# Pacing of the per-edge key/value row gathers on the GpSimd queue in the gated-attention sweep

A Trainium2 kernel in raw Bass, reviewed for correctness before it was run.

## The reference

~~~python
import numpy as np
import jax
import jax.numpy as jnp
def _softmax(x, axis=-1):
    return jax.nn.softmax(x, axis=axis)
def _gelu(x):
    return jax.nn.gelu(x, approximate=True)
def _silu(x):
    return jax.nn.silu(x)
def _sigmoid(x):
    return jax.nn.sigmoid(x)
def _layernorm(x, axis=-1, eps=1e-05):
    m = jnp.mean(x, axis=axis, keepdims=True)
    v = jnp.var(x, axis=axis, keepdims=True)
    return (x - m) / jnp.sqrt(v + eps)
def _scatter_add(tgt, idx, src, axis=0):
    return tgt.at[idx].add(src)
def _segment_sum(src, seg, n):
    return jax.ops.segment_sum(src, seg, n)
kernel_name = 'mk_gnn_resnorm_d4_gnn_r32_1ccc1c'
def setup_inputs(seed: int=0):
    np.random.seed(seed)
    _w = jnp.asarray
    def _rec_inputs():
        import jax
        import jax.numpy as jnp
        _gk = jax.random.key(seed)
        x = -0.0005121 + 1.001 * jax.random.normal(jax.random.fold_in(_gk, 1), (3125, 64), jnp.float32)
        src = jax.random.randint(jax.random.fold_in(_gk, 2), (100000,), 0, 3125, jnp.int32)
        dst = jax.random.randint(jax.random.fold_in(_gk, 3), (100000,), 0, 3125, jnp.int32)
        _o = jnp.argsort(dst, stable=True)
        src = src[_o]
        dst = dst[_o]
        edge_attr_2 = -0.000414295 + 0.999828 * jax.random.normal(jax.random.fold_in(_gk, 12), (100000, 2), jnp.float32)
        edge_attr_64 = -8.16379e-05 + 0.999858 * jax.random.normal(jax.random.fold_in(_gk, 13), (100000, 64), jnp.float32)
        return (x, src, dst, edge_attr_2, edge_attr_64)
    x, src, dst, edge_attr_2, edge_attr_64 = _rec_inputs()
    def _L0_gnn_setup():
        import jax, jax.numpy as jnp
        import numpy as np
        N = 50000
        EG = 50000
        IN = 64
        OUT = 64
        H = 4
        D = OUT // H
        key = jax.random.key(seed)
        ks = jax.random.split(key, 12)
        s = 1.0 / np.sqrt(IN)
        return {'x': jax.random.normal(ks[0], (N, IN), jnp.float32), 'edge_attr': jax.random.normal(ks[1], (EG, IN), jnp.float32), 'edge_index': jax.random.randint(ks[2], (2, EG), 0, N, jnp.int32), 'Wq': jax.random.uniform(ks[3], (OUT, IN), jnp.float32, -s, s), 'bq': jax.random.uniform(ks[4], (OUT,), jnp.float32, -s, s), 'Wk': jax.random.uniform(ks[5], (OUT, IN), jnp.float32, -s, s), 'bk': jax.random.uniform(ks[6], (OUT,), jnp.float32, -s, s), 'We': jax.random.uniform(ks[7], (OUT, IN), jnp.float32, -s, s), 'be': jax.random.uniform(ks[8], (OUT,), jnp.float32, -s, s), 'Wv': jax.random.uniform(ks[9], (OUT, IN), jnp.float32, -s, s), 'bv': jax.random.uniform(ks[10], (OUT,), jnp.float32, -s, s)}
    _L0_gnn_all = _L0_gnn_setup()
    _L0_gnn_in = {k: v for k, v in _L0_gnn_all.items() if k in ('Wq', 'bq', 'Wk', 'bk', 'We', 'be', 'Wv', 'bv')}
    del _L0_gnn_all
    def _L1_gnn_setup():
        import jax, jax.numpy as jnp
        import numpy as np
        NUM_NODES = 3125
        EMBED_DIM = 64
        NUM_LAYERS = 3
        NUM_EDGES = 100000
        def _lightgcn_embedding(emb, edge_index):
            n = emb.shape[0]
            src, dst = (edge_index[0], edge_index[1])
            deg = jax.ops.segment_sum(jnp.ones(src.shape[0], dtype=emb.dtype), dst, num_segments=n)
            deg_inv_sqrt = jnp.where(deg > 0, jax.lax.rsqrt(jnp.maximum(deg, 1.0)), 0.0)
            w = deg_inv_sqrt[src] * deg_inv_sqrt[dst]
            x = emb
            out = emb
            for _ in range(NUM_LAYERS):
                x = jax.ops.segment_sum(w[:, None] * x[src], dst, num_segments=n)
                out = out + x
            return out / (NUM_LAYERS + 1)
        key = jax.random.key(seed)
        k_emb, k_edge = jax.random.split(key)
        emb = jax.random.normal(k_emb, (NUM_NODES, EMBED_DIM), dtype=jnp.float32) * 0.1
        edge_index = jax.random.randint(k_edge, (2, NUM_EDGES), 0, NUM_NODES, dtype=jnp.int64)
        return {'emb': emb, 'edge_index': edge_index}
    _L1_gnn_all = _L1_gnn_setup()
    _L1_gnn_in = {k: v for k, v in _L1_gnn_all.items() if k in ()}
    del _L1_gnn_all
    def _L2_gnn_setup():
        import jax, jax.numpy as jnp
        import numpy as np
        N_NODES = 3125
        N_EDGES = 100000
        DIM = 64
        key = jax.random.key(seed)
        k1, k2, k3, k4 = jax.random.split(key, 4)
        features = jax.random.normal(k1, (N_NODES, DIM), dtype=jnp.float32)
        attn_w = jax.random.normal(k2, (2 * DIM,), dtype=jnp.float32) / np.sqrt(2 * DIM)
        src = jax.random.randint(k3, (N_EDGES,), 0, N_NODES, dtype=jnp.int32)
        dst = jax.random.randint(k4, (N_EDGES,), 0, N_NODES, dtype=jnp.int32)
        return {'features': features, 'attn_w': attn_w, 'src': src, 'dst': dst}
    _L2_gnn_all = _L2_gnn_setup()
    _L2_gnn_in = {k: v for k, v in _L2_gnn_all.items() if k in ('attn_w',)}
    del _L2_gnn_all
    def _L3_gnn_setup():
        import jax, jax.numpy as jnp
        import numpy as np
        K = 3
        SLOPE = 0.01
        N_NODES = 50000
        N_EDGES = 25000
        D_IN = 64
        D_OUT = 64
        E_DIM = 2
        def _moments(z_e, Wm_list):
            moms = [z_e]
            mu = z_e.mean(axis=0, keepdims=True)
            for k in range(2, K + 1):
                mk = jnp.mean((z_e - mu) ** k, axis=0)
                mk = jnp.sign(mk) * jnp.abs(mk) ** (1.0 / k)
                moms.append(mk @ Wm_list[k - 2].T)
            return moms
        key = jax.random.key(seed)
        ks = jax.random.split(key, 10)
        s = 0.1
        return {'h': jax.random.normal(ks[0], (N_NODES, D_IN), dtype=jnp.float32), 'e': jax.random.normal(ks[1], (N_EDGES, E_DIM), dtype=jnp.float32), 'src': jax.random.randint(ks[2], (N_EDGES,), 0, N_NODES), 'dst': jax.random.randint(ks[3], (N_EDGES,), 0, N_NODES), 'W_fc': jax.random.normal(ks[4], (D_OUT, D_IN), dtype=jnp.float32) * s, 'W_attn': jax.random.normal(ks[5], (1, 2 * D_OUT * K + E_DIM), dtype=jnp.float32) * s, 'W_edge': jax.random.normal(ks[6], (E_DIM, E_DIM), dtype=jnp.float32) * s, 'W_e2n': jax.random.normal(ks[7], (D_OUT, E_DIM), dtype=jnp.float32) * s, 'W_m1': jax.random.normal(ks[8], (D_OUT, D_OUT), dtype=jnp.float32) * s, 'W_m2': jax.random.normal(ks[9], (D_OUT, D_OUT), dtype=jnp.float32) * s}
    _L3_gnn_all = _L3_gnn_setup()
    _L3_gnn_in = {k: v for k, v in _L3_gnn_all.items() if k in ('W_fc', 'W_attn', 'W_edge', 'W_e2n', 'W_m1', 'W_m2')}
    del _L3_gnn_all
    return {'x': x, 'src': src, 'dst': dst, 'edge_attr_2': edge_attr_2, 'edge_attr_64': edge_attr_64, 'L0_gnn_Wq': _L0_gnn_in['Wq'], 'L0_gnn_bq': _L0_gnn_in['bq'], 'L0_gnn_Wk': _L0_gnn_in['Wk'], 'L0_gnn_bk': _L0_gnn_in['bk'], 'L0_gnn_We': _L0_gnn_in['We'], 'L0_gnn_be': _L0_gnn_in['be'], 'L0_gnn_Wv': _L0_gnn_in['Wv'], 'L0_gnn_bv': _L0_gnn_in['bv'], 'L2_gnn_attn_w': _L2_gnn_in['attn_w'], 'L3_gnn_W_fc': _L3_gnn_in['W_fc'], 'L3_gnn_W_attn': _L3_gnn_in['W_attn'], 'L3_gnn_W_edge': _L3_gnn_in['W_edge'], 'L3_gnn_W_e2n': _L3_gnn_in['W_e2n'], 'L3_gnn_W_m1': _L3_gnn_in['W_m1'], 'L3_gnn_W_m2': _L3_gnn_in['W_m2']}
def reference(x, src, dst, edge_attr_2, edge_attr_64, L0_gnn_Wq, L0_gnn_bq, L0_gnn_Wk, L0_gnn_bk, L0_gnn_We, L0_gnn_be, L0_gnn_Wv, L0_gnn_bv, L2_gnn_attn_w, L3_gnn_W_fc, L3_gnn_W_attn, L3_gnn_W_edge, L3_gnn_W_e2n, L3_gnn_W_m1, L3_gnn_W_m2):
    import jax
    import jax.numpy as jnp
    def _L0_gnn_ref(x, edge_attr, edge_index, Wq, bq, Wk, bk, We, be, Wv, bv):
        import jax, jax.numpy as jnp
        import numpy as np
        N = 50000
        EG = 50000
        IN = 64
        OUT = 64
        H = 4
        D = OUT // H
        n = x.shape[0]
        Qh = (x @ Wq.T + bq).reshape(n, H, D)
        Kh = (x @ Wk.T + bk).reshape(n, H, D)
        Vh = (x @ Wv.T + bv).reshape(n, H, D)
        Ee = (edge_attr @ We.T + be).reshape(-1, H, D)
        src = edge_index[0]
        dst = edge_index[1]
        score = (Kh[src] * Qh[dst] * (1.0 / np.sqrt(D)) * Ee).sum(-1)
        score = jnp.exp(jnp.clip(score, -5.0, 5.0))
        msg = Vh[src] * score[..., None]
        wV = jax.ops.segment_sum(msg, dst, num_segments=n)
        return wV.reshape(n, H * D)
    def _L1_gnn_ref(emb, edge_index):
        import jax, jax.numpy as jnp
        import numpy as np
        NUM_NODES = 3125
        EMBED_DIM = 64
        NUM_LAYERS = 3
        NUM_EDGES = 100000
        def _lightgcn_embedding(emb, edge_index):
            n = emb.shape[0]
            src, dst = (edge_index[0], edge_index[1])
            deg = jax.ops.segment_sum(jnp.ones(src.shape[0], dtype=emb.dtype), dst, num_segments=n)
            deg_inv_sqrt = jnp.where(deg > 0, jax.lax.rsqrt(jnp.maximum(deg, 1.0)), 0.0)
            w = deg_inv_sqrt[src] * deg_inv_sqrt[dst]
            x = emb
            out = emb
            for _ in range(NUM_LAYERS):
                x = jax.ops.segment_sum(w[:, None] * x[src], dst, num_segments=n)
                out = out + x
            return out / (NUM_LAYERS + 1)
        return _lightgcn_embedding(emb, edge_index)
    def _L2_gnn_ref(features, attn_w, src, dst):
        import jax, jax.numpy as jnp
        import numpy as np
        N_NODES = 3125
        N_EDGES = 100000
        DIM = 64
        n = features.shape[0]
        d = features.shape[1]
        a_src, a_dst = (attn_w[:d], attn_w[d:])
        s_src = features @ a_src
        s_dst = features @ a_dst
        e = jax.nn.leaky_relu(s_src[src] + s_dst[dst], negative_slope=0.01)
        emax = jax.ops.segment_max(e, dst, num_segments=n)
        ee = jnp.exp(e - emax[dst])
        denom = jax.ops.segment_sum(ee, dst, num_segments=n)
        alpha = ee / denom[dst]
        h = jax.ops.segment_sum(alpha[:, None] * features[src], dst, num_segments=n)
        return jax.nn.elu(h)
    def _L3_gnn_ref(h, e, src, dst, W_fc, W_attn, W_edge, W_e2n, W_m1, W_m2):
        import jax, jax.numpy as jnp
        import numpy as np
        K = 3
        SLOPE = 0.01
        N_NODES = 50000
        N_EDGES = 25000
        D_IN = 64
        D_OUT = 64
        E_DIM = 2
        def _moments(z_e, Wm_list):
            moms = [z_e]
            mu = z_e.mean(axis=0, keepdims=True)
            for k in range(2, K + 1):
                mk = jnp.mean((z_e - mu) ** k, axis=0)
                mk = jnp.sign(mk) * jnp.abs(mk) ** (1.0 / k)
                moms.append(mk @ Wm_list[k - 2].T)
            return moms
        N = h.shape[0]
        D = W_fc.shape[0]
        z = h @ W_fc.T
        z_src = z[src]
        z_dst = z[dst]
        ex = e @ W_edge.T
        wm = [W_m1, W_m2]
        src_m = _moments(z_src, wm)
        dst_m = _moments(z_dst, wm)
        wa = W_attn[0]
        blk = [wa[i * D:(i + 1) * D] for i in range(2 * K)]
        w_e = wa[2 * K * D:]
        a = z_src @ blk[0] + z_dst @ blk[K] + ex @ w_e
        for k in range(1, K):
            a = a + src_m[k] @ blk[k] + dst_m[k] @ blk[K + k]
        att = jnp.where(a > 0, a, SLOPE * a)
        m = jax.ops.segment_max(att, dst, num_segments=N)
        expv = jnp.exp(att - m[dst])
        denom = jax.ops.segment_sum(expv, dst, num_segments=N)
        w = expv / denom[dst]
        ez = ex @ W_e2n.T
        msg = w[:, None] * (z_src + ez)
        return jax.ops.segment_sum(msg, dst, num_segments=N)
    edge_index = jnp.stack([src, dst])
    x = _layernorm(x + _L0_gnn_ref(x, edge_attr_64, edge_index, L0_gnn_Wq, L0_gnn_bq, L0_gnn_Wk, L0_gnn_bk, L0_gnn_We, L0_gnn_be, L0_gnn_Wv, L0_gnn_bv), axis=-1)
    x = _layernorm(x + _L1_gnn_ref(x, edge_index), axis=-1)
    x = _layernorm(x + _L2_gnn_ref(x, L2_gnn_attn_w, src, dst), axis=-1)
    x = _layernorm(x + _L3_gnn_ref(x, edge_attr_2, src, dst, L3_gnn_W_fc, L3_gnn_W_attn, L3_gnn_W_edge, L3_gnn_W_e2n, L3_gnn_W_m1, L3_gnn_W_m2), axis=-1)
    return x
_drawn_inputs = setup_inputs
def setup_inputs(seed=0):
    import zlib
    import numpy as np
    out = dict(_drawn_inputs(seed))
    spreads = {}
    factors = {'edge_attr_2': 8.0,
     'L0_gnn_bq': 5.915,
     'L0_gnn_bk': 5.269,
     'L0_gnn_be': 5.094,
     'L3_gnn_W_edge': 8.0,
     'L3_gnn_W_e2n': 8.0,
     'L3_gnn_W_m1': 8.0,
     'L3_gnn_W_m2': 55.533,
     'L3_gnn_W_attn': 5.152}
    for name, (base, spread) in spreads.items():
        noise = np.random.default_rng([zlib.crc32(name.encode()), seed]).standard_normal(out[name].shape)
        drawn = base * np.exp(spread * noise) if base else spread * noise
        out[name] = jnp.asarray(drawn.astype(out[name].dtype))
    for name, factor in factors.items():
        out[name] = (out[name] * factor).astype(out[name].dtype)
    return out
~~~

## The kernel before

This version passed the check below.

Parts that the change does not touch are left out, as marked.

~~~python
import numpy as np
import concourse.bass as bass
from concourse import mybir
from contextlib import ExitStack, nullcontext
fp32, i32, u8 = mybir.dt.float32, mybir.dt.int32, mybir.dt.uint8
i8 = mybir.dt.int8
bf16, fp16, fp8 = mybir.dt.bfloat16, mybir.dt.float16, mybir.dt.float8e4
ALU, ACT, AX = mybir.AluOpType, mybir.ActivationFunctionType, mybir.AxisListType
P = 128
N, D, E = 3125, 64, 100000
H, DH = 4, 16
NT = -(-N // P)
NP = NT * P
NL = N - (NT - 1) * P
C = 8
ST = P * C
G = -(-E // ST)
PL = (E - (G - 1) * ST) // C
W = 64
TB = -(-(G * C) // P)
TE = E // P
GT = 2
GG = C // GT
WC = 14
KC = NT * WC
DIV = -(-(1 << 16) // WC)
RS = 4
NS = 2
IT = G // NS
BF = 3
NONE = 1.0e6
TL = G * C
UT = 16
TW = 6
QT, QW = 4, 20
UW = 88
KH = NT * TW
ND = 24
NU = -(-TL // UT)
LAST = -(-E // P) - (NU - 1) * UT
SLOTS = 7
LOW_RING = 8
PS = 4
MISS = 2 * UT + UT // QT
SPREAD = 60.0
EA_AT = 96
FEW = 1.0e5
EDGE = 2.0
FP8_ONE = EDGE * 2.0 ** -9
HOP_SCALE = 4096.0
U_SPREAD = 7.0
V_DEPTH = 60.0
PART_SCALE = 4096.0
FAR = -1.0e30
LOW = -1.0e20
EPS = 1e-5
RT = 7
KW = 5 * P
NK = NP // KW
MT = 4
assert G % NS == 0 and (E - (G - 1) * ST) % C == 0
def build(nc, x, src, dst, edge_attr_2, edge_attr_64, Wq, bq, Wk, bk, We, be, Wv, bv,
          attn_w, W_fc, W_attn, W_edge, W_e2n, W_m1, W_m2, out):
    ctx = ExitStack()
    with ctx:
        def sb(name, shape, dt=fp32):
            return ctx.enter_context(nc.sbuf_tensor(name, shape, dt))
        def sem(name):
            return ctx.enter_context(nc.semaphore(name))
        def dram(name, shape, dt=fp32):
            return nc.dram_tensor(name, shape, dt, kind="Internal").ap()
        def short_sem(name):
            return nc.alloc_semaphore(name=name)
# ... lines 74 to 150 left out
        bank = [ctx.enter_context(nc.psum_tensor(f"bank{i}", [P, 512], fp32)) for i in range(8)]
# ... lines 152 to 155 left out
        def sb(name, shape, dt=fp32):
            return holder[0].enter_context(nc.sbuf_tensor(name, shape, dt))
# ... lines 158 to 311 left out
                dve.drain()
                nc.vector.tensor_copy(hi_f, lo_r)
                dve.drain().then_inc(s_rows, 1)
                dve.wait_ge(s_tiles, 1)
                rest = G * C - 4 * P
                for into, (b0, b1) in ((tile_lo, (0, 1)), (tile_hi, (2, 5)), (tile_rel0, (6, 7))):
                    flat = into[:, :, :].rearrange("p a b -> p (a b)")
                    nc.vector.tensor_copy(flat[:, 0:4 * P], bank[b0][:, :])
                    nc.vector.tensor_copy(flat[:, 4 * P:G * C], bank[b1][:, 0:rest])
                nc.vector.tensor_copy(tile_dst[:, 0:4 * P], bank[6][:, :])
                nc.vector.tensor_copy(tile_dst[:, 4 * P:TL], bank[7][:, 0:rest])
                dve.drain().then_inc(s_flat, 1)
                nc.vector.tensor_reduce(lowest[:, 0:G * GG], tile_rel0[:, :, :], AX.X, ALU.min)
                dve.drain().then_inc(s_base, 1)
                dve.wait_ge(s_edges, 32)
                nc.vector.tensor_copy(dst_rel0[:, :, :], dst_i[:, :, :])
                dve.wait_ge(s_basec, 1)
                nc.vector.tensor_reduce(lowest_col[:, :], bank[0][:, :].rearrange("p (k e) -> p k e", k=4), AX.X, ALU.min)
                dve.drain()
                for k in range(4):
                    nc.vector.tensor_scalar(lowest_diag[:, k, :], ident[:, :], lowest_col[:, k:k + 1], None, ALU.mult)
                dve.drain().then_inc(s_bdiag, 1)
                dve.wait_ge(s_brep, 1)
                nc.vector.tensor_copy(group_base[:, :], bank[1][:, :])
                dve.drain()
                groups = group_base[:, 0:G * GG]
                nc.vector.tensor_reduce(super_base[:, :], groups.rearrange("p (g q) -> p g q", q=GG), AX.X, ALU.min)
                nc.vector.tensor_tensor(tile_rel0[:, :, :], tile_rel0[:, :, :], bc(groups, 2, GT), ALU.subtract)
                nc.vector.tensor_copy(base0[:, :, 1:1 + GG], group_base[0:1, 0:G * GG].rearrange("p (g q) -> p g q", q=GG))
                dve.drain()
                nc.vector.tensor_copy(base0[:, :, 0], super_base[0:1, :])
                nc.vector.tensor_tensor(dst_rel0[:, :, :], dst_rel0[:, :, :], bc(super_base[:, :], 2, C), ALU.subtract)
                nc.vector.scalar_tensor_tensor(tile_rel[:, :, :], tile_rel0[:, :, :], NONE / 10, tile_rel0[:, :, :], ALU.is_lt, ALU.mult)
                dve.drain()
                nc.vector.tensor_reduce(span[:, 2:3], dst_rel0[:, 0:G - 1, :], AX.XY, ALU.max)
                nc.vector.tensor_reduce(span[0:PL, 3:4], dst_rel0[0:PL, G - 1, :], AX.X, ALU.max)
                nc.vector.tensor_reduce(span[:, 1:2], tile_rel[:, :, :], AX.XY, ALU.max)
                dve.drain()
                nc.vector.tensor_reduce(span[:, 0:1], span[:, 2:4], AX.X, ALU.max)
                dve.drain().then_inc(s_sp, 1)
                dve.wait_ge(s_spt, 1)
                nc.vector.tensor_reduce(sweeps_f[:, 0:2], bank[2][0:1, 0:2 * P].rearrange("a (k e) -> a k e", k=2), AX.X, ALU.max)
                dve.drain()
                nc.vector.tensor_scalar(sweeps_f[:, 1:2], sweeps_f[:, 1:2], float(DIV), None, ALU.mult)
                dve.drain()
                nc.vector.tensor_copy(sweeps_i[:, 2:4], sweeps_f[:, 0:2])
                dve.drain()
                nc.vector.tensor_scalar(sweeps_i[:, 4:5], sweeps_i[:, 2:3], W.bit_length() - 1, None, ALU.arith_shift_right)
                nc.vector.tensor_scalar(sweeps_i[:, 5:6], sweeps_i[:, 3:4], 16, None, ALU.arith_shift_right)
                dve.drain()
                nc.vector.tensor_copy(sweeps_f[:, 0:2], sweeps_i[:, 4:6])
                dve.drain()
                nc.vector.tensor_tensor(sweeps_f[:, 2:3], sweeps_f[:, 0:1], sweeps_f[:, 1:2], ALU.max)
                dve.drain()
                nc.vector.tensor_scalar(sweeps_i[:, 0:1], sweeps_f[:, 0:1], 1.0, None, ALU.add)
                nc.vector.tensor_scalar(sweeps_i[:, 1:2], sweeps_f[:, 2:3], 1.0, None, ALU.add)
                nc.vector.tensor_scalar(tile_hiw[:, :, :], tile_hi[:, :, :], float(WC), 1.0, ALU.mult, ALU.add)
            @block.tensor
            def _(pe):
                def turn_x(k):
                    if k >= 2:
                        pe.wait_ge(s_copied, k - 1)
                    for j, t in enumerate(XT0[k]):
                        last = nc.tensor.transpose(bank[3 + k % 2][0:D, j * P:(j + 1) * P], xrow[:, t, :], ident[:, :])
                    last.then_inc(s_turned, 1)
                def multiply(k):
                    if k >= 2:
                        pe.wait_ge(s_taken, k - 1)
                    for j, t in enumerate(MM0[k]):
                        last = nc.tensor.matmul(bank[5 + k % 2][:, j * 3 * D:(j + 1) * 3 * D], xT0[0:D + 1, t * P:(t + 1) * P], wcat[:, :], start=True, stop=True)
                    last.then_inc(s_done, 1)
                pe.wait_ge(s_const, 4)
                pe.wait_ge(s_w, 16 * 9)
                for i in range(3):
                    nc.tensor.transpose(bank[3][0:D, i * D:(i + 1) * D], wrow[:, i, :], ident[0:D, 0:D])
                nc.tensor.transpose(bank[4][:, 0:P], webd_row[:, :], ident[:, :]).then_inc(s_wt, 1)
                pe.wait_ge(s_rows, 1)
                for rows_of, (b0, b1) in ((lo_f, (0, 1)), (hi_f, (2, 5)), (dst_f, (6, 7))):
                    for k in range(TB):
                        last = nc.tensor.transpose(bank[b0 if k < 4 else b1][:, k % 4 * P:(k % 4 + 1) * P], rows_of[:, k, :], ident[:, :])
                last.then_inc(s_tiles, 1)
                pe.wait_ge(s_wcopied, 1)
                pe.wait_ge(s_x, 16)
                pe.wait_ge(s_xtail, 16)
                for k in range(len(XT0)):
                    turn_x(k)
                pe.wait_ge(s_base, 1)
                for k in range(4):
                    last = nc.tensor.transpose(bank[0][:, k * P:(k + 1) * P], lowest[:, k * P:(k + 1) * P], ident[:, :])
                last.then_inc(s_basec, 1)
                pe.wait_ge(s_copied, len(XT0))
                pe.wait_ge(s_ones, 1)
                pe.wait_ge(s_flat, 1)
                for k in range(4):
                    multiply(k)
                pe.wait_ge(s_bdiag, 1)
                for k in range(4):
                    last = nc.tensor.matmul(bank[1][:, k * P:(k + 1) * P], ones[:, :], lowest_diag[:, k, :], start=True, stop=True)
                last.then_inc(s_brep, 1)
                for k in range(4, len(MM0)):
                    multiply(k)
                pe.wait_ge(s_sp, 1)
                nc.tensor.transpose(bank[2][0:1, 0:P], span[:, 0:1], ident[:, :])
                nc.tensor.transpose(bank[2][0:1, P:2 * P], span[:, 1:2], ident[:, :]).then_inc(s_spt, 1)
        starting.close()
        holder[0] = counting
        by_tile = "(t p) f -> p t f"
        def start_sweep(dve, ready, counting=False):
            nc.vector.tensor_scalar(dst_rel[:, :, :], dst_rel[:, :, :], float(-W), None, ALU.add)
            nc.vector.tensor_scalar(base[:, :, 0:1], base[:, :, 0:1], float(W), float(NP), ALU.add, ALU.min)
            if counting:
                nc.vector.tensor_scalar(base[:, :, 1:1 + GG], base[:, :, 1:1 + GG], float(WC), float(NP), ALU.add, ALU.min)
                nc.vector.tensor_scalar(tile_rel[:, :, :], tile_rel[:, :, :], float(-WC), None, ALU.add)
                dve.drain()
                rel = tile_rel[:, :, :].rearrange("p a b -> p (a b)")
                key, far_key = (t[:, :, :].rearrange("p a b -> p (a b)") for t in (tile_key, edge_scratch))
                nc.vector.tensor_tensor(key, rel, tile_hiw[:, :, :].rearrange("p a b -> p (a b)"), ALU.add)
                nc.vector.tensor_scalar(far_key, rel, 0.0, None, ALU.is_ge)
                dve.drain()
                nc.vector.tensor_tensor(key, key, far_key, ALU.mult)
                dve.drain()
                nc.vector.scalar_tensor_tensor(far_key, rel, float(WC), key, ALU.is_lt, ALU.mult)
                dve.drain()
                nc.vector.tensor_scalar(key, far_key, -1.0, None, ALU.add)
            dve.drain()
            nc.vector.tensor_copy(base_i[:, :, :], base[:, :, :])
            dve.drain().then_inc(ready, 1)
        def reset_windows(dve, counting=False):
            nc.vector.tensor_scalar(dst_rel[:, :, :], dst_rel0[:, :, :], float(W), None, ALU.add)
            nc.vector.tensor_scalar(base[:, :, :], base0[:, :, :], float(-W), None, ALU.add)
            if counting:
                nc.vector.tensor_scalar(tile_rel[:, :, :], tile_rel0[:, :, :], float(WC), None, ALU.add)
                dve.drain()
                nc.vector.tensor_scalar(base[:, :, 1:1 + GG], base0[:, :, 1:1 + GG], float(-WC), None, ALU.add)
                nc.vector.memset(base[:, :, 1 + GG:8], 0.0)
            else:
                dve.drain()
                nc.vector.memset(base[:, :, 1:8], 0.0)
            nc.vector.memset(acc[:, :], 0.0)
            dve.drain()
        def forget_rows(pool, rows_in, slot_free, cleared, done):
            pool.wait_ge(slot_free, done)
            pass_on(pool)
            for s, one in enumerate(rows_in):
                nc.gpsimd.inc_swdge_sem([one], [len(range(s, G, len(rows_in))) * C * 16], mode="sub")
            pool.sem_inc(cleared, 1)
        def sweeps(eng, which=0):
            return eng.value_load(sweeps_i[0:1, which:which + 1], min_val=1, max_val=NP // WC + 1)
        def spans(eng, g):
            return nc.values_load_multi_w_load_instructions(
                base_i[0:1, bass.ds(g, 1), 0:1].rearrange("a g k -> a (g k)"), engines=[eng.engine], min_val=0, max_val=NP,
                skip_runtime_bounds_check_because="start_sweep keeps them within 0 and NP")[1][0]
        passed = sem("passed")
        def pass_on(eng):
            eng.sem_inc(passed, 1)
        ea_main = edge_attr_64[0:(G - 1) * ST, :].rearrange("(g p c) f -> g p (c f)", p=P, c=C)
        ea_last = edge_attr_64[(G - 1) * ST:E, :].rearrange("(p c) f -> p (c f)", c=C)
        src_main = src[0:(G - 1) * ST].rearrange("(g p c) -> g p c", p=P, c=C)
        src_last = src[(G - 1) * ST:E].rearrange("(p c) -> p c", c=C)
        def load_idx(sp, g, s, last, into):
            if last:
                sp.dma_start(idx[0:PL, s, :], src_last).then_inc(into, 16)
            else:
                sp.dma_start(idx[:, s, :], src_main[bass.ds(g, 1), :, :].rearrange("g p c -> (g p) c")).then_inc(into, 16)
        gating = ExitStack()
        ctx.enter_context(gating)
        holder[0] = gating
        hotT = sb("hotT", [P, C // 2, P])
        qwin = sb("qwin", [P, RS, 2, D])
        be_parts = sb("be_parts", [BF, C, D], bf16)
        be_rest = sb("be_rest", [BF, 2, D])
        be_part = sb("be_part", [BF, BF, D], bf16)
        ones_b = sb("ones_b", [BF, P], bf16)
        eaT = sb("eaT", [P, C * D])
        prod = sb("prod", [P, C * D])
        msg = sb("msg", [P, C, D + 1])
        hots = sb("hots", [P, 2, C, W])
        def pipelined(eng, front, step):
            front(0, 0, 1)
            with eng.Fori(0, G // RS) as it:
                for s in range(RS):
                    step(it * RS + s, s, it + 1, (it * RS + s + 1, (s + 1) % RS, it + 1 + (s + 1) // RS))
            for g in range(G - G % RS, G):
                step(g, g % RS, g // RS + 1, (g + 1, (g + 1) % RS, (g + 1) // RS + 1) if g + 1 < G else None)
        def each(eng, step):
            with eng.Fori(0, G // RS) as it:
                for s in range(RS):
                    step(it * RS + s, s, it + 1)
            for g in range(G - G % RS, G):
                step(g, g % RS, g // RS + 1)
        def uses(s):
            return len(range(s, G, RS))
        begun = short_sem("a_begun")
        slot_free, idx_in = short_sem("a_slot_free"), [short_sem(f"a_idx{s}") for s in range(RS)]
        ea_in, kv_in = [short_sem(f"a_ea{s}") for s in range(RS)], [short_sem(f"a_kv{s}") for s in range(RS)]
        hot_ok, ea_t, ea_ts, hot_t, hot_ts = short_sem("a_hot"), short_sem("a_eaT"), short_sem("a_eaTs"), short_sem("a_hotT"), short_sem("a_hotTs")
        ee_ok, qd_ok, sc_ok, ex_ok, msg_ok, sum_ok = (short_sem("a_ee"), short_sem("a_qd"), short_sem("a_score"), short_sem("a_exp"), short_sem("a_msg"), short_sem("a_sum"))
        cleared, q_in = short_sem("a_cleared"), short_sem("a_queries")
        key_ok, lo_ok, count_ok, bank_free = short_sem("a_key"), short_sem("a_lo"), short_sem("a_count"), short_sem("a_count_added")
        count_clear = short_sem("a_count_cleared")
        STREAK = 4
        loop_sems = [begun, slot_free, *idx_in, *ea_in, hot_ok, ea_t, ea_ts, hot_t, hot_ts, ee_ok, qd_ok, sc_ok, ex_ok, msg_ok, sum_ok,
                     cleared, q_in, key_ok, lo_ok, count_ok, bank_free, count_clear]
        nc.clear_and_free_semaphores(early_sems)
        with nc.Block() as block:
            @block.sync
            def _(sp):
                nj = sweeps(sp, 1)
                with sp.Fori(0, nj) as j:
                    sp.wait_ge(slot_free, j * G + RS)
                    pass_on(sp)
                    def load(g, s, m):
                        last = isinstance(g, int) and g == G - 1
                        sp.wait_ge(slot_free, j * G + g + 1)
                        pass_on(sp)
                        load_idx(sp, g, s, last, idx_in[s])
                        if last:
                            sp.dma_start(ea[0:PL, s, :], ea_last).then_inc(ea_in[s], 16)
                        else:
                            at = bass.ds(g, 1)
                            sp.dma_start(ea[:, s, :], ea_main[at, :, :].rearrange("g p n -> (g p) n")).then_inc(ea_in[s], 16)
                    each(sp, load)
                sp.wait_ge(kept, 16 * 4)
            @block.gpsimd
            def _(pool):
                nj = sweeps(pool, 1)
                with pool.Fori(0, nj) as j:
                    def gather(g, s, m):
                        pool.wait_ge(idx_in[s], (j * uses(s) + m) * 16)
                        pass_on(pool)
                        for c in range(C):
                            nc.gpsimd.indirect_dma_start(
                                kv[:, s, c, :], None, kv_tab, bass.IndirectOffsetOnAxis(ap=idx[:, s, c:c + 1], axis=0)
                            ).then_inc(kv_in[s], 16)
                            if c % STREAK == STREAK - 1:
                                pool.wait_ge(kv_in[s], m * (16 * C) - 16 * (C - 1 - c))
                                pass_on(pool)
                    each(pool, gather)
                    forget_rows(pool, kv_in, slot_free, cleared, (j + 1) * G + RS)
            @block.vector
            def _(dve):
                nj = sweeps(dve, 1)
                dve.sem_inc(slot_free, RS)
                dve.sem_inc(cleared, 1)
                nc.vector.memset(count_i[:, 0:NT * 2 * D], 0)
                nc.vector.memset(msg[:, :, D:D + 1], 1.0)
                nc.vector.memset(qwin[:, :, :, :], 0.0)
                nc.vector.memset(ones_b[:, :], 1.0)
                rest = be_row[:, :]
                for k in range(BF):
                    nc.vector.tensor_copy(be_part[:, k, :], rest)
                    dve.drain()
                    if k + 1 < BF:
                        nc.vector.tensor_tensor(be_rest[:, k, :], rest, be_part[:, k, :], ALU.subtract)
                        dve.drain()
                        rest = be_rest[:, k, :]
                nc.vector.tensor_scalar(be_rest[:, 0, :], be_part[:, 0, :], ident[0:BF, 0:1], None, ALU.mult)
                dve.drain()
                for k in range(1, BF):
                    nc.vector.scalar_tensor_tensor(be_rest[:, k % 2, :], be_part[:, k, :], ident[0:BF, k:k + 1], be_rest[:, (k - 1) % 2, :], ALU.mult, ALU.add)
                    dve.drain()
                nc.vector.tensor_copy(be_parts[:, :, :], bc(be_rest[:, (BF - 1) % 2, :], 1, C))
                reset_windows(dve, True)
                dve.sem_inc(bank_free, 2)
                dve.wait_ge(count_clear, 1)
                with dve.Fori(0, nj) as j:
                    dve.wait_ge(cleared, j + 1)
                    pass_on(dve)
                    start_sweep(dve, begun, True)
                    def node_hots(g, s, m):
                        nc.vector.tensor_tensor(hots[:, s % 2, :, :], bc(dst_rel[:, bass.ds(g, 1), :].rearrange("p g c -> p (g c)"), 2, W),
                                                bc(iota[:, 0:W], 1, C), ALU.is_equal).then_inc(hot_ok, 1)
                    def key_hots(g, s, m):
                        keys = tile_key[:, bass.ds(g, 1), :].rearrange("p g c -> p (g c)")
                        for c in range(C):
                            last = nc.vector.tensor_scalar(key_hot[:, c, :], iota_key[:, :], keys[:, c:c + 1], None, ALU.is_equal)
                        last.then_inc(key_ok, 1)
                    def front(g, s, m):
                        node_hots(g, s, m)
                        key_hots(g, s, m)
                    def step(g, s, m, after):
                        n = j * G + g + 1
                        def add_counts(q):
                            at = count[:, :, bass.ds(group_at[q], WC)]
                            dve.wait_ge(count_ok, j * (G * GG) + g * GG + q + 1)
                            nc.vector.tensor_tensor(at, at, bank[6 + q % 2][:, 0:KC].rearrange("p (h w) -> p h w", w=WC),
                                                    ALU.add).then_inc(bank_free, 1)
                        kvs = kv[:, s, :, :]
                        dve.wait_ge(kv_in[s], m * (16 * C))
                        dve.wait_ge(ee_ok, n)
                        nc.vector.tensor_tensor(prod[:, :].rearrange("p (c f) -> p c f", c=C),
                                                bank[3][:, :].rearrange("p (c f) -> p c f", c=C), kvs[:, :, 0:D], ALU.mult)
                        b, *group_at = nc.values_load_multi_w_load_instructions(
                            base_i[0:1, bass.ds(g, 1), 0:1 + GG].rearrange("a g k -> a (g k)"), engines=[mybir.EngineType.DVE],
                            min_val=0, max_val=NP,
                            skip_runtime_bounds_check_because="start_sweep keeps them within 0 and NP")[1]
                        dve.drain()
                        dve.wait_ge(qd_ok, n)
                        nc.vector.tensor_tensor(prod[:, :], prod[:, :], bank[4][:, :], ALU.mult)
                        dve.drain()
                        nc.vector.tensor_reduce(score[:, :], prod[:, :].rearrange("p (a d) -> p a d", d=DH), AX.X, ALU.add)
                        dve.drain()
                        nc.vector.tensor_scalar(score[:, :], score[:, :], -5.0, 5.0, ALU.max, ALU.min).then_inc(sc_ok, 1)
                        add_counts(0)
                        if after:
                            node_hots(*after)
                        dve.drain()
                        add_counts(1)
                        dve.wait_ge(ex_ok, n)
                        nc.vector.tensor_tensor(msg[:, :, 0:D].rearrange("p c (h d) -> p c h d", h=H),
                                                kvs[:, :, D:2 * D].rearrange("p c (h d) -> p c h d", h=H),
                                                bc(expo[:, :].rearrange("p (c h) -> p c h", h=H), 3, DH), ALU.mult).then_inc(msg_ok, 1)
                        for q in range(2, GG):
                            dve.drain()
                            add_counts(q)
                        if after:
                            key_hots(*after)
                        dve.wait_ge(sum_ok, n)
                        nc.vector.tensor_tensor(acc[0:D + 1, bass.ds(b, W)], acc[0:D + 1, bass.ds(b, W)], bank[5][0:D + 1, 0:W], ALU.add).then_inc(slot_free, 1)
                        dve.drain()
                    pipelined(dve, front, step)
            @block.scalar
            def _(act):
                nj = sweeps(act, 1)
                for i, t in enumerate((tile_lo[:, :, :].rearrange("p g c -> p (g c)"), tile_hi[:, :, :].rearrange("p g c -> p (g c)"), tile_dst)):
                    act.dma_start(edge_tab[i], t).then_inc(kept, 16)
                act.dma_start(lo_tab.rearrange("(k r) e -> r k e", r=P), lo_rows.rearrange("p (k e) -> p k e", k=TB)).then_inc(kept, 16)
                for at, end in ((NT * 2 * D, free_at), (by_dve, count_i.shape[1])):
                    last = nc.scalar.activation(lent[:, at:end], zeros_b[:, 0:1].to_broadcast([P, end - at]), ACT.Copy)
                last.then_inc(count_clear, 1)
                with act.Fori(0, nj) as j:
                    act.wait_ge(begun, j + 1)
                    pass_on(act)
                    def front(g, s, m):
                        n = j * G + g + 1
                        act.wait_ge(slot_free, n)
                        pass_on(act)
                        b = spans(act, g)
                        for i in range(2):
                            act.dma_start(qwin[i * W:(i + 1) * W, s, i, :], q_tab[bass.ds(b, W), :]).then_inc(q_in, 16)
                        act.wait_ge(ea_t, n)
                        nc.scalar.activation(eaT[:, :], bank[0][:, :], ACT.Copy).then_inc(ea_ts, 1)
                        act.wait_ge(hot_t, n)
                        nc.scalar.activation(hotT[:, :, :].rearrange("p c e -> p (c e)"), bank[1][:, :], ACT.Copy).then_inc(hot_ts, 1)
                        los = tile_lo[:, bass.ds(g, 1), :].rearrange("p g c -> p (g c)")
                        for c in range(C):
                            nc.scalar.activation(lo_dist[:, c, :], iota_neg[:, :], ACT.Abs, bias=los[:, c:c + 1])
                        act.drain()
                        if not (isinstance(g, int) and g == 0):
                            act.wait_ge(count_ok, j * (G * GG) + g * GG)
                            pass_on(act)
                        nc.scalar.activation(lo_hot[:, :, :], lo_dist[:, :, :], ACT.Relu, bias=edge_col, scale=-EDGE).then_inc(lo_ok, 1)
                    def step(g, s, m, after):
                        act.wait_ge(sc_ok, j * G + g + 1)
                        nc.scalar.activation(expo[:, :], score[:, :], ACT.Exp).then_inc(ex_ok, 1)
                        if after:
                            front(*after)
                    pipelined(act, front, step)
            @block.tensor
            def _(pe):
                nj = sweeps(pe, 1)
                with pe.Fori(0, nj) as j:
                    def turn_edges(g, s, m):
                        pe.wait_ge(ea_in[s], (j * uses(s) + m) * 16)
                        pass_on(pe)
                        for q in range(4):
                            last = nc.tensor.transpose(bank[0][:, q * P:(q + 1) * P], ea[:, s, q * P:(q + 1) * P], ident[:, :])
                        last.then_inc(ea_t, 1)
                    def turn_hots(g, s, m):
                        pe.wait_ge(hot_ok, j * G + g + 1)
                        pass_on(pe)
                        for c in range(0, C, 2):
                            last = nc.tensor.transpose(bank[1][:, c // 2 * P:(c // 2 + 1) * P],
                                                       hots[:, s % 2, c:c + 2, :].rearrange("p c n -> p (c n)"), ident[:, :])
                        last.then_inc(hot_t, 1)
                    def edge_products(g, s, m):
                        n = j * G + g + 1
                        pe.wait_ge(ea_ts, n)
                        for q in range(4):
                            nc.tensor.matmul(bank[3][:, q * P:(q + 1) * P], eaT[:, q * P:(q + 1) * P], webd[:, :],
                                             start=q == 0, stop=False, skip_group_check=True)
                        last = nc.tensor.matmul(bank[3][:, :], ones_b[:, :], be_parts[:, :, :].rearrange("a c f -> a (c f)"),
                                                start=False, stop=True, skip_group_check=True)
                        last.then_inc(ee_ok, 1)
                        pe.wait_ge(hot_ts, n)
                        pe.wait_ge(q_in, n * 32)
                        for c in range(0, C, 2):
                            last = nc.tensor.matmul(bank[4][:, c * D:(c + 2) * D], hotT[:, c // 2, :],
                                                    qwin[:, s, :, :].rearrange("p a f -> p (a f)"), start=True, stop=True)
                        last.then_inc(qd_ok, 1)
                    def front(g, s, m):
                        turn_edges(g, s, m)
                        turn_hots(g, s, m)
                        edge_products(g, s, m)
                    def step(g, s, m, after):
                        n = j * G + g + 1
                        def count_group(q):
                            pe.wait_ge(bank_free, j * (G * GG) + g * GG + q + 1)
                            pass_on(pe)
                            for i in range(GT):
                                c = GT * q + i
                                last = nc.tensor.matmul(bank[6 + q % 2][:, 0:KC], lo_hot[:, c, :], key_hot[:, c, :], start=i == 0, stop=i == GT - 1)
                            last.then_inc(count_ok, 1)
                        pe.wait_ge(key_ok, n)
                        pe.wait_ge(lo_ok, n)
                        for q in range(2):
                            count_group(q)
                        if after:
                            turn_edges(*after)
                        for q in range(2, GG):
                            count_group(q)
                        if after:
                            turn_hots(*after)
                        pe.wait_ge(msg_ok, n)
                        for c in range(C):
                            last = nc.tensor.matmul(bank[5][0:D + 1, 0:W], msg[:, c, :], hots[:, s % 2, c, :], start=c == 0, stop=c == C - 1)
                        last.then_inc(sum_ok, 1)
                        if after:
                            edge_products(*after)
                    pipelined(pe, front, step)
        gating.close()
        groups = [range(t, min(t + RT, NT)) for t in range(0, NT, RT)]
        def turn_sums(pe, M, turned):
            for k, ts in enumerate(groups):
                for i, t in enumerate(ts):
                    last = nc.tensor.transpose(bank[k][:, i * M:(i + 1) * M], acc[0:M, t * P:(t + 1) * P], ident[0:M, 0:M])
                last.then_inc(turned, 1)
        def take_sums(dve, M, turned):
            for k, ts in enumerate(groups):
                dve.wait_ge(turned, k + 1)
                nc.vector.tensor_copy(rows[:, ts[0]:ts[-1] + 1, 0:M], bank[k][:, 0:len(ts) * M].rearrange("p (t m) -> p t m", m=M))
        var_ok, std_ok = sem("variance_ready"), sem("deviation_ready")
        norms = []
        def norm(dve, nth):
            nc.vector.tensor_reduce(stat[:, 0, :], xrow[:, :, :], AX.X, ALU.add)
            dve.drain()
# ... lines 748 to 980 left out
        HG = [range(t, min(t + 2, NT)) for t in range(0, NT, 2)]
# ... lines 982 to 1432 left out
        EV = 8
# ... lines 1434 to 1436 left out
        SPANS = [range(0, 7), range(7, 13), range(13, 19), range(19, NT)]
        MS = max(len(ts) for ts in SPANS) * P
        MR = 7
# ... lines 1440 to 1442 left out
        diag = work_diag = ctx.enter_context(nc.sbuf_tensor("diag", [P, 2, MT, P], fp32))
# ... lines 1444 to 1520 left out
        LOTS = [slice(0, 5), slice(5, 13), slice(13, NT)]
# ... lines 1522 to 1524 left out
        SR = 4
# ... lines 1526 to 1541 left out
        TD = ND * UT
# ... lines 1543 to 1561 left out
        PR = 14
# ... lines 1563 to 1598 left out
        offsets = ctx.enter_context(nc.sbuf_tensor("offsets", [1, 2 * TL + TL // QT + NU], i32))
# ... lines 1600 to 1863 left out
        NPU = NU - ND
# ... lines 1865 to 1879 left out
        CHECK_AT = 3
# ... lines 1881 to 1889 left out
        XP = [range(j, min(j + 4, -(-NT // 2))) for j in range(0, -(-NT // 2), 4)]
        ZG = [range(0, 14, 2), range(1, 14, 2), range(15, NT, 2), range(14, NT, 2)]
        z_bank = (4, 6, 7, 5)
        WG = [range(k, min(k + 3, TB)) for k in range(0, TB, 3)]
        HALF = [slice(0, 13), slice(13, NT)]
# ... lines 1895 to 2448 left out
        ME = EA_AT + 2
# ... lines 2450 to 2517 left out
_INS = ["x", "src", "dst", "edge_attr_2", "edge_attr_64", "L0_gnn_Wq", "L0_gnn_bq", "L0_gnn_Wk", "L0_gnn_bk",
        "L0_gnn_We", "L0_gnn_be", "L0_gnn_Wv", "L0_gnn_bv", "L2_gnn_attn_w", "L3_gnn_W_fc", "L3_gnn_W_attn",
        "L3_gnn_W_edge", "L3_gnn_W_e2n", "L3_gnn_W_m1", "L3_gnn_W_m2"]
def kernel(**inputs):
# ... lines 2522 to 2525 left out
    for name in _INS:
        a = np.ascontiguousarray(inputs[name])
        arrays[f"in_{name}"] = a
        args.append(nc.dram_tensor(f"in_{name}", a.shape, mybir.dt.from_np(a.dtype), kind="ExternalInput").ap())
    out = nc.dram_tensor("out_0", (N, D), fp32, kind="ExternalOutput").ap()
# ... lines 2531 to 2533 left out
~~~

## The change

For each group of 1024 edges, the GpSimd engine gathers key/value rows with eight indirect DMAs into one of four slots, counting completions on that slot's semaphore. The earlier code issued four gathers, waited for all four to land, and then issued the next four. The change replaces these drains with a sliding window. After issuing gather `c`, the engine waits only for the completion count of the `c` gathers before it, so descriptor generation for the next gather overlaps the transfer still in flight while the number outstanding stays small.

~~~diff
--- before.py
+++ after.py
@@ -508,9 +508,8 @@
         ee_ok, qd_ok, sc_ok, ex_ok, msg_ok, sum_ok = (short_sem("a_ee"), short_sem("a_qd"), short_sem("a_score"), short_sem("a_exp"), short_sem("a_msg"), short_sem("a_sum"))
         cleared, q_in = short_sem("a_cleared"), short_sem("a_queries")
         key_ok, lo_ok, count_ok, bank_free = short_sem("a_key"), short_sem("a_lo"), short_sem("a_count"), short_sem("a_count_added")
         count_clear = short_sem("a_count_cleared")
-        STREAK = 4
         loop_sems = [begun, slot_free, *idx_in, *ea_in, hot_ok, ea_t, ea_ts, hot_t, hot_ts, ee_ok, qd_ok, sc_ok, ex_ok, msg_ok, sum_ok,
                      cleared, q_in, key_ok, lo_ok, count_ok, bank_free, count_clear]
         nc.clear_and_free_semaphores(early_sems)
         with nc.Block() as block:
@@ -542,10 +541,10 @@
                         for c in range(C):
                             nc.gpsimd.indirect_dma_start(
                                 kv[:, s, c, :], None, kv_tab, bass.IndirectOffsetOnAxis(ap=idx[:, s, c:c + 1], axis=0)
                             ).then_inc(kv_in[s], 16)
-                            if c % STREAK == STREAK - 1:
-                                pool.wait_ge(kv_in[s], m * (16 * C) - 16 * (C - 1 - c))
+                            if c:
+                                pool.wait_ge(kv_in[s], m * (16 * C) - 16 * (C - c))
                                 pass_on(pool)
                     each(pool, gather)
                     forget_rows(pool, kv_in, slot_free, cleared, (j + 1) * G + RS)
             @block.vector
~~~

## The check

The check is the build for the chip, then a run in the instruction-level simulator with its race detector on. The run must end, and the outputs must be finite and agree with the reference within bounds. The ways it can end:

A. it passes
B. a data race: two accesses to the same memory (SBUF, PSUM or DRAM) that nothing orders, a PSUM bank conflict among them
C. a semaphore race: a wait that different increments can meet, or an increment or clear that is not ordered with a wait and can change what the wait sees
D. deadlock or hang: instructions wait on each other for ever, whether the build finds the cycle, the simulator stops, or the run times out
E. NaN or inf turns up in an output or on the way
F. wrong values: finite, but they differ from the reference by more than the check allows
G. a read of memory that was never written or still holds another tile's data, or an access out of bounds
H. the build refuses the kernel: no space, an operand or instruction that the hardware rules do not allow, or a check of the builder such as low-precision accumulation
I. the chip stops the program with an error

## The review, before the run

The only changed code is the throttle in `gather`. `STREAK` is gone, and no remaining code shown uses it.

**Counts.** Each slot use has C = 8 gathers of +16, so 128 per use. Slots 0 and 1 have 25 uses (G = 98) and slots 2 and 3 have 24. `forget_rows` subtracts `len(range(s, G, 4)) * C * 16`, which is 3200 or 3072, so every sweep starts from zero. With m = 1 the new waits are 16, 32, … 112 for c = 1 … 7. Each asks for no more than has been issued, so no wait is unreachable and there is no deadlock here.

**Least trusted place: which increments meet the new wait.**
- Old code: after c = 3 it waited for (m-1)·128 + 64 with exactly four gathers issued. After c = 7 it waited for m·128 with eight issued. Both thresholds equalled everything issued on `kv_in[s]`, so only one set of increments could meet them.
- New code: `pool.wait_ge(kv_in[s], m * (16 * C) - 16 * (C - c))` runs after c+1 gathers have been issued but asks for only c of them. At c = 1, gathers 0 and 1 can both be in flight, up to +32 can arrive, and the wait is for 16. Gather 1 can supply it, gather 0 can supply it, or part of each.
- The same holds at every later c. At c = 2 the previous wait proved only that 16 arrived, not that gather 0 landed, so three gathers may be partly complete.
- No line orders the increment of gather c against that of gather c-1. They share the GpSimd queue, but the Trainium skill ("DMA: Bandwidth & Descriptors") says a DMA's +16 comes from engines that finish independently. It also says two in-flight DMAs sharing one semaphore can meet an intermediate threshold early. Queue order is therefore no proof.
- This is a wait that different increments can meet. The DMA waits visible elsewhere avoid the shape: `q_in` is awaited at `n * 32` before the next pair is issued, `idx_in[s]` and `ea_in[s]` carry one load per use, and `kept` is awaited at its total of 64.

**Does the ambiguity corrupt data?** No. The Pool wait is only a throttle. The vector engine reads `kv[:, s, :, :]` after `dve.wait_ge(kv_in[s], m * (16 * C))`, the full count. Values would be right if the run were allowed to finish, so a failure would be a semaphore-race report and not wrong numbers.

**Slot reuse.** Gather 7 may still be in flight when Pool moves on. Reuse of `kv[s]` and `idx[s]` is still ordered: the vector engine waits for the full count and increments `slot_free`, SP waits on `slot_free` and reloads `idx`, and Pool waits on `idx_in[s]`. Safe.

**Clear.** `forget_rows` waits for `slot_free` at (j+1)·G + RS. That follows the vector engine's last full-count wait on every slot, so the subtraction comes after all increments. `cleared` gates the next sweep. Safe.

**Ring pressure.** At a slot boundary, gather 7 of one slot can overlap gathers 0 and 1 of the next, so the counts suggest about three outstanding against four before. Not worse.

**Shapes, banks, numerics.** Destinations, indices, dtypes, PSUM use and arithmetic are unchanged. The short last group (PL = 84) is handled as before. No new uninitialised read, NaN source or build restriction appears.

**What would make it pass.** If the simulator treats GpSimd-queue DMAs as completing strictly in issue order, threshold 16c would mean exactly gathers 0 … c-1. The code shows nothing that establishes this.

Chances: A 29%, B 3%, C 62%, D 2%, E 0.5%, F 1%, G 1%, H 1%, I 0.5%.

Forecast: C.

## The result

The version failed with a semaphore race.

~~~text
SemaphoreRace: Pool (I-544) waits for semaphore $138 a_kv0 >= 16, which can be met by Pool (I-535) (incremented it to 16) and also by Pool (I-538) (incremented it to 32): on hardware the wait may pass after either.
~~~

## The repair

A later version passed the same check. Against the failing version:

~~~diff
--- before.py
+++ after.py
@@ -497,19 +497,20 @@
             with eng.Fori(0, G // RS) as it:
                 for s in range(RS):
                     step(it * RS + s, s, it + 1)
             for g in range(G - G % RS, G):
                 step(g, g % RS, g // RS + 1)
         def uses(s):
             return len(range(s, G, RS))
         begun = short_sem("a_begun")
         slot_free, idx_in = short_sem("a_slot_free"), [short_sem(f"a_idx{s}") for s in range(RS)]
-        ea_in, kv_in = [short_sem(f"a_ea{s}") for s in range(RS)], [short_sem(f"a_kv{s}") for s in range(RS)]
+        ea_in = [short_sem(f"a_ea{s}") for s in range(RS)]
+        kv_even, kv_odd = ([short_sem(f"a_kv_{of}{s}") for s in range(RS)] for of in ("even", "odd"))
         hot_ok, ea_t, ea_ts, hot_t, hot_ts = short_sem("a_hot"), short_sem("a_eaT"), short_sem("a_eaTs"), short_sem("a_hotT"), short_sem("a_hotTs")
         ee_ok, qd_ok, sc_ok, ex_ok, msg_ok, sum_ok = (short_sem("a_ee"), short_sem("a_qd"), short_sem("a_score"), short_sem("a_exp"), short_sem("a_msg"), short_sem("a_sum"))
         cleared, q_in = short_sem("a_cleared"), short_sem("a_queries")
         key_ok, lo_ok, count_ok, bank_free = short_sem("a_key"), short_sem("a_lo"), short_sem("a_count"), short_sem("a_count_added")
         count_clear = short_sem("a_count_cleared")
         loop_sems = [begun, slot_free, *idx_in, *ea_in, hot_ok, ea_t, ea_ts, hot_t, hot_ts, ee_ok, qd_ok, sc_ok, ex_ok, msg_ok, sum_ok,
                      cleared, q_in, key_ok, lo_ok, count_ok, bank_free, count_clear]
         nc.clear_and_free_semaphores(early_sems)
         with nc.Block() as block:
@@ -535,24 +536,29 @@
             def _(pool):
                 nj = sweeps(pool, 1)
                 with pool.Fori(0, nj) as j:
                     def gather(g, s, m):
                         pool.wait_ge(idx_in[s], (j * uses(s) + m) * 16)
                         pass_on(pool)
                         for c in range(C):
                             nc.gpsimd.indirect_dma_start(
                                 kv[:, s, c, :], None, kv_tab, bass.IndirectOffsetOnAxis(ap=idx[:, s, c:c + 1], axis=0)
-                            ).then_inc(kv_in[s], 16)
+                            ).then_inc((kv_even, kv_odd)[c % 2][s], 16)
                             if c:
-                                pool.wait_ge(kv_in[s], m * (16 * C) - 16 * (C - c))
+                                pool.wait_ge((kv_odd, kv_even)[c % 2][s], m * (16 * C // 2) - 16 * (C // 2 - 1 - (c - 1) // 2))
                                 pass_on(pool)
                     each(pool, gather)
-                    forget_rows(pool, kv_in, slot_free, cleared, (j + 1) * G + RS)
+                    pool.wait_ge(slot_free, (j + 1) * G + RS)
+                    pass_on(pool)
+                    for s in range(RS):
+                        for one in (kv_even[s], kv_odd[s]):
+                            nc.gpsimd.inc_swdge_sem([one], [uses(s) * (C // 2) * 16], mode="sub")
+                    pool.sem_inc(cleared, 1)
             @block.vector
             def _(dve):
                 nj = sweeps(dve, 1)
                 dve.sem_inc(slot_free, RS)
                 dve.sem_inc(cleared, 1)
                 nc.vector.memset(count_i[:, 0:NT * 2 * D], 0)
                 nc.vector.memset(msg[:, :, D:D + 1], 1.0)
                 nc.vector.memset(qwin[:, :, :, :], 0.0)
                 nc.vector.memset(ones_b[:, :], 1.0)
@@ -590,19 +596,20 @@
                         key_hots(g, s, m)
                     def step(g, s, m, after):
                         n = j * G + g + 1
                         def add_counts(q):
                             at = count[:, :, bass.ds(group_at[q], WC)]
                             dve.wait_ge(count_ok, j * (G * GG) + g * GG + q + 1)
                             nc.vector.tensor_tensor(at, at, bank[6 + q % 2][:, 0:KC].rearrange("p (h w) -> p h w", w=WC),
                                                     ALU.add).then_inc(bank_free, 1)
                         kvs = kv[:, s, :, :]
-                        dve.wait_ge(kv_in[s], m * (16 * C))
+                        dve.wait_ge(kv_even[s], m * (16 * C // 2))
+                        dve.wait_ge(kv_odd[s], m * (16 * C // 2))
                         dve.wait_ge(ee_ok, n)
                         nc.vector.tensor_tensor(prod[:, :].rearrange("p (c f) -> p c f", c=C),
                                                 bank[3][:, :].rearrange("p (c f) -> p c f", c=C), kvs[:, :, 0:D], ALU.mult)
                         b, *group_at = nc.values_load_multi_w_load_instructions(
                             base_i[0:1, bass.ds(g, 1), 0:1 + GG].rearrange("a g k -> a (g k)"), engines=[mybir.EngineType.DVE],
                             min_val=0, max_val=NP,
                             skip_runtime_bounds_check_because="start_sweep keeps them within 0 and NP")[1]
                         dve.drain()
                         dve.wait_ge(qd_ok, n)
~~~

## Why

**The fault.** All eight gathers of one slot use increment `.then_inc(kv_in[s], 16)`. After the change the Pool engine issues gather `c` and then executes `pool.wait_ge(kv_in[s], m * (16 * C) - 16 * (C - c))`. When that wait runs, c + 1 gathers have been issued in this use of the slot, but the threshold covers only c of them. One more gather's increment has been issued than the wait asks for, on the same semaphore.

**How the message arises.**
- The tool names `a_kv0 >= 16`. With C = 8 the threshold is 128m − 16(8 − c), with c from 1 to 7. It equals 16 only for m = 1, c = 1, so this is the first wait of slot 0's first use in a sweep.
- Gathers 0 and 1 have been issued by then, each worth +16. They are the two increments the tool lists, one taking the semaphore to 16 and the other to 32.
- Nothing orders their completions. Either can supply the 16, so the wait does not say which gather has landed. The tool puts it as "on hardware the wait may pass after either."
- Every later c has the same shape: at c = 2 the wait asks for 32 with 48 issued.

The old code lacked this shape. With `STREAK = 4` it waited for 64 after four gathers and 128 after eight (m = 1). Each threshold was the whole of what had been issued, so only one set of increments could meet it.

**The repair.** The increment becomes `.then_inc((kv_even, kv_odd)[c % 2][s], 16)`, and the wait after gather c goes to the opposite semaphore, `(kv_odd, kv_even)[c % 2][s]`. Its threshold is 64m − 16(3 − (c − 1)//2). For m = 1:
- c = 1 waits for even ≥ 16, gather 0 only; gather 1 is on odd.
- c = 2 waits for odd ≥ 16, gather 1; gather 2 is on even.
- c = 3 waits for even ≥ 32, gathers 0 and 2; c = 7 waits for even ≥ 64, gathers 0, 2, 4 and 6.

Gather c + 1 is issued only after gather c − 1 has been awaited on the semaphore the two share. So each semaphore has at most one gather in flight, and each threshold equals everything issued on it. Gather 7 is the one that Pool does not await. Before slot `s` is used again, the vector engine waits for the full odd count and raises `slot_free`, SP reloads the index, and Pool waits on `idx_in[s]`. This is a cure: each wait can now be met by one definite set of gathers only, and the sliding window is kept.

The other lines follow from the split. The vector engine waits for `m * (16 * C // 2)` on both semaphores, which together cover all eight gathers. The inlined replacement of the `forget_rows` call subtracts `uses(s) * (C // 2) * 16` from each, because the helper's amount, `C * 16` per use, would be twice too much. They keep the counts right but do not themselves remove the race.

**Not settled.** The message does not give the sweep. Only this one race is reported, so whether the later waits would each be reported is not run.

## On a chip

For the values, probably only the checker objects: the wait is a throttle, and the vector engine reads `kv[:, s, :, :]` only after `dve.wait_ge(kv_in[s], m * (16 * C))`, the full count. The ambiguity itself is real on hardware: the Trainium skill page on DMA says transfers sharing a semaphore can meet an intermediate threshold before the earlier one has fully landed. No chip run is shown.

## The review in hindsight

The forecast was right. The deciding step was comparing issued with awaited at each wait: the wait "runs after c+1 gathers have been issued but asks for only c of them", with the c = 1 case worked out as 16 awaited against 32 possible. That is the wait and the pair of increments the tool reports. The review also refused to let the shared GpSimd queue stand in for completion order, and separated the race report from wrong values by finding the vector engine's full-count wait.

One side estimate is loose. "about three outstanding against four before. Not worse" counts only one leftover gather from the previous slot. Pool has no wait that covers the last gather of a slot until that slot is reused or the sweep ends, so by the waits alone three earlier slots can each have one gather's worth (16 increments) missing. With the two of the current slot that makes five gathers' worth, against four under the old code. This did not bear on the result, and in the repair too Pool moves on to the next slot without having awaited the last gather of a slot.

## What to carry to other kernels

When a batch drain is turned into a sliding window over DMAs, compare at each wait the total issued on that semaphore with the threshold. If more has been issued than is awaited and the awaited ones are not already proved complete, different increments can meet the wait, and sharing an issuing queue does not order their completions. Give each transfer that may be in flight its own semaphore, two in alternation for a window of two, check that everything issued on a semaphore has been awaited before the next transfer is issued on it, and then correct the consumers' full-count waits and the amounts subtracted at reset.
